# A change to a kernel

A Trainium2 kernel in raw Bass. Each change is traced through the code before it is run; then its result is given, and at the end why.

## The inputs

From the reference program:

~~~python
kernel_name = 'mk_seq_preln_d1_jaxref_r4_b1bb38'
~~~

The reference program's inputs, by name, type and shape:

~~~text
L0_attn_q_x: float32 [4, 2048, 256]
L0_attn_ln1_w: float32 [256]
L0_attn_ln1_b: float32 [256]
L0_attn_wq: float32 [256, 256]
L0_attn_bq: float32 [256]
L0_attn_wk: float32 [256, 256]
L0_attn_bk: float32 [256]
L0_attn_wv: float32 [256, 256]
L0_attn_bv: float32 [256]
L0_attn_wo: float32 [256, 256]
L0_attn_bo: float32 [256]
L0_attn_ln2_w: float32 [256]
L0_attn_ln2_b: float32 [256]
L0_attn_fc_w: float32 [256, 1024]
L0_attn_fc_b: float32 [1024]
L0_attn_proj_w: float32 [1024, 256]
L0_attn_proj_b: float32 [256]
L0_ffn_gate_w: float32 [8, 256]
L0_ffn_gate_b: float32 [8]
L0_ffn_expert_w: float32 [8, 256, 256]
L0_ffn_expert_b: float32 [8, 256]
~~~

## The kernel

This version passes the check below. Parts that the changes do not touch are left out, as marked.

~~~python
import numpy as np
from contextlib import ExitStack
import concourse.bass as bass
from concourse import mybir
BATCH, SEQ, D = 4, 2048, 256
H, HD = 16, 16
MLP = 4 * D
E = 8
TOP = 2
P = 128
NC = D // P
NM = MLP // P
T = 512
SUB = T // P
TILES = BATCH * SEQ // T
PER_BATCH = SEQ // T
RING = 4
XRING = 5
QKRING = 3
X2RING = 1
VRING = 3
SLOTS = 4
NQ = 4
QT = T // NQ
HALF = QT // 2
TB = 2
TA = 2 * TB
BLOCK = TA * H
KG = HALF // (2 * TA)
ROUNDS = 4
TERMS = ((0, 0), (1, 0), (0, 1))
EPS = 1e-5
DEN_EPS = 1e-6
LAG = {"L": -1, "DS": -1, "D1": -1, "X": -1, "DV": -1, "DQ": -1, "DK": -1, "K0": 1, "K1": 1, "VL": 1, "B0": 1, "B8": 1,
       "Y": 2, "YB": 2, "NS0": 2, "NL0": 2, "NS1": 2, "NL1": 2, "N0": 2, "N": 2, "A2": 2, "R": 2, "SA": 2, "H": 2, "J7": 3, "JA": 3, "XS": 4, "J2": 4, "Z": 4, "E": 4,
       "XL": 7, "F1": 7, "F3": 7, "F4": 7, "FX": 7, "F2": 7}
TAIL = ["DV", "DQ", "DK", "A2", "F1", "R", "B0", "F3", "F4", "SA", "H", "B8", "FX", "F2"]
HEAD_TAIL = ["XL", "E", "X", "J7", "JA", "YB", "G", "N", *TAIL]
FULL_TAIL = ["XL", "X", "J7", "JA", "YB", "E", "N", *TAIL]
MERGED = ["L", "XS", "M1", "J2", "Y", "NS0", "M2", "NL0", "K0", "DS", "Z", "M3", "NS1", "D1", "M4", "NL1", "VL", "N0", "K1"]
EARLY = ["L", "M1", "Y", "NS0", "M2", "NL0", "K0", "DS", "M3", "NS1", "D1", "M4", "NL1", "VL", "N0", "K1", "X", "J7", "JA", "YB",
         "N", "DV", "DQ", "A2", "R", "DK", "SA", "B0", "B8", "H"]
def experts(t):
    return [f"F1:{t}", f"F3:{t}", f"F4:{t}", f"FX:{t}"]
def iterations():
    yield 0, ["WV", "DS:0", "L:1", "D1:0", "X:0", "DV:0", "DS:1", "DQ:0", "L:2", "D1:1", "DK:0"]
    yield 1, ["X:1", "K0", "WS", "VL", "DV:1", "DQ:1", "DS:2", "L:3", "DK:1", "D1:2", "B0", "B8", "K1"]
    yield 2, ["K0", "Y", "B1", "NS0", "X:2", "DV:2", "B2", "NL0", "DQ:2", "B3", "NS1", "NL1", "VL", "N0", "K1",
              "DS:3", "D1:3", "DK:2", "YB", "X:3", "DV:3", "N", "DQ:3", "A2", "R", "DK:3", "SA", "B0", "B8", "H"]
    yield 3, EARLY
    for i in range(4, 7):
        yield i, [
            s for t in EARLY for s in {"L": ["L", "XS"], "Y": ["J2", "Y"], "M3": ["Z", "M3"], "YB": ["YB", "E"]}.get(t, [t])]
    for i in range(7, TILES):
        names = MERGED + (HEAD_TAIL if i % PER_BATCH == PER_BATCH - 1 else FULL_TAIL)
        yield i, [s for s in names if i < TILES - 1 or s not in ("L", "DS", "D1", "X", "DV", "DQ", "DK")]
    yield 16, ["XS", "M1", "J2", "Y", "NS0", "M2", "NL0", "K0", "Z", "M3", "NS1", "M4", "NL1", "VL", "N0", "K1", "XL",
               "J7", "JA", "YB", "E", "N", "F1", "F3", "F4", "A2", "R", "SA", "B0", "B8", "H", "FX", "F2"]
    yield 17, ["XS", "M1", "J2", "Y", "NS0", "M2", "NL0", "Z", "M3", "NS1", "M4", "NL1", "N0", "XL",
               "J7", "JA", "YB", "E", "N", "F1", "F3", "F4", "A2", "R", "SA", "H", "FX", "F2"]
    yield 18, ["XS", "C1", "J2", "C2", "Z", "C3", "C4", "XL:11", "J7", "JA", "E", "XS:15", "J2:15", "F1:11", "Z:15", "F3:11",
               "F4:11", "FX:11", "E:15", "F2:11", "G:15", "XL:12"]
    yield 19, experts(12)
    for t in range(13, TILES):
        yield t + 7, [f"F1:{t}", f"F2:{t - 1}", f"XL:{t}", *experts(t)[1:]]
    yield 23, ["F2:15"]
def of_round(r):
    return "BC" if r[0] == "M" else r[0], int(r[1]) - 1
def rounds(name):
    out = {}
    for r in range(ROUNDS):
        c, b = {
            "pw_full0": (1, 0), "pw_free0": (1, 0), "pw_full1": (1, 0), "pw_free1": (1, 0), "rest_ready": (2, 0),
            "sa_full0": (0, r % 2 == 0), "sa_free0": (0, r % 2 == 0), "sa_full1": (0, r % 2 == 0), "sa_free1": (0, r % 2 == 0),
            "sc_full": (0, r == 1), "sc_free": (0, r == 1),
        }[name]
        out.update({f"B{r + 1}": int(b), f"C{r + 1}": int(c), f"M{r + 1}": int(b) + int(c)})
    return out
INC = {
    "sa_full0": {"X": 1, "DV": 1, "DK": 1, **rounds("sa_full0")}, "sa_free0": {"X": 1, "DV": 1, "DK": 1, **rounds("sa_free0")},
    "sa_full1": {"X": 1, "DV": 1, "DK": 1, **rounds("sa_full1")}, "sa_free1": {"X": 1, "DV": 1, "DK": 1, **rounds("sa_free1")},
    "sb_full0": {"E": 1, "A2": 1}, "sb_free0": {"E": 1, "A2": 1}, "sb_full1": {"E": 1, "A2": 1}, "sb_free1": {"E": 1, "A2": 1},
    "pw_full0": {"WV": 1, "WS": 1, "DQ": 1, "F1": 1, "H": 1, "G": 1, **rounds("pw_full0")},
    "pw_free0": {"WV": 1, "WS": 1, "DQ": 1, "F1": 1, "H": 1, "G": 1, **rounds("pw_free0")},
    "pw_full1": {"DQ": 1, "F1": 1, "H": 1, **rounds("pw_full1")},
    "pw_free1": {"DQ": 1, "F1": 1, "H": 1, **rounds("pw_free1")},
    "sc_full": {"B8": 1, **rounds("sc_full")}, "sc_free": {"B8": 1, **rounds("sc_free")},
    "pj_full0": {"J7": 1, "F3": 1, "F2": 1}, "pj_free0": {"JA": 1, "F3": 1, "F2": 1},
    "pj_full1": {"J7": 1, "F3": 1, "F2": 1}, "pj_free1": {"JA": 1, "F3": 1, "F2": 1},
    "x_in": {"L": 16},
    "x2_out": {"XS": 16}, "x2_in": {"XL": 16},
    "var_ready": {"DS": 1, "A2": 1}, "rstd_ready": {"DS": 1, "A2": 1},
    "varz_ready": {"J2": 1}, "rstdz_ready": {"J2": 1},
    "xhat_ready": {"D1": 1},
    "f_ready": {"DQ": NC, "DK": NC},
    "q_out": {"DQ": 32}, "k_out": {"DK": 32}, "v_out": {"DV": 16 * 2 * SUB},
    "kq_in0": {"K0": 32 * NQ}, "kq_in1": {"K1": 32 * NQ}, "v_in": {"VL": 32 * TA},
    "nd_out": {"NS0": 16, "NS1": 16}, "num_in0": {"NL0": 48}, "num_in1": {"NL1": 48},
    "attnT_ready": {"N": 1},
    "y_ready": {"Y": 1}, "yb_ready": {"YB": 1}, "s_ready": {"P": 1, "SA": 1},
    "h_ready": {"R": 1}, "rest_ready": rounds("rest_ready"), "h_round": {"H": NC},
    "z_ready": {"Z": 1},
    "bv_ready": {"WV": 1}, "v_ready": {"DV": 2}, "pool_ready": {"G": 1}, "logit_ready": {"G": 1}, "gexp_ready": {"G": 1}, "gate_ready": {"G": 1},
    "acc_ready": {"P": 1, "F1": 2, "F4": 2},
    "out_stored": {"P": 16, "F2": 16},
    "dve_chain": {"N0": 2, "N": 3, "DS": 2, "A2": 2, "J2": 2, "G": 13},
    "xw_in": {"P": 16, "FX": 32 * E}, "x_mm": {"P": 1, "FX": 2 * E}, "x_ge": {"P": 1, "FX": 2 * E},
    "x_sum": {"P": 1, "FX": 2 * E},
    "choice_ready": {"G": 1}, "chosen_in": {"P": 16, "G": 64},
    "pool_chain": {"YB": 1},
}
PARTS = {"DQ": (0, NC), "DK": (NC, 2 * NC)}
class Place:
    def __init__(self, name, i, base, names):
        self.stage, _, t = name.partition(":")
        self.i, self.base = i, base
        self.t = int(t) if t else i - LAG[self.stage] if self.stage in LAG else None
        self.sum_pending = self.stage in ("F1", "F2") and names[0].startswith("F1") and names[1].startswith("F2")
    def at(self, name, more=0):
        return self.base[name] + more
def walk(run):
    base = {name: by.get("P", 0) for name, by in INC.items()}
    for i, names in iterations():
        for name in names:
            place = Place(name, i, base, names)
            run(place)
            base = {sem: value + INC[sem].get(place.stage, 0) for sem, value in base.items()}
def build(nc, x, wqkv, wo, fcw, pjw, gw, ew, eb, cols, rows, ident_d, mask_d, out):
    f32 = mybir.dt.float32
    f32r = mybir.dt.float32r
    ALU = mybir.AluOpType
    ACT = mybir.ActivationFunctionType
    AX = mybir.AxisListType.X
    ctx = ExitStack()
    with ctx:
        def sb(name, shape, dt=f32):
            return ctx.enter_context(nc.sbuf_tensor(name, shape, dt))
        def sem(name):
            return ctx.enter_context(nc.semaphore(name))
        w_qkv = sb("w_qkv", [P, 3, NC, D])
# ... lines 141 to 146 left out
        NCOL = 4 * NC + 3 * NC + NM
# ... lines 148 to 174 left out
        xhT = sb("xhT", [P, NC, T])
# ... lines 176 to 178 left out
        feat_v = sb("feat_v", [P, SUB, D])
# ... lines 180 to 187 left out
        bv = sb("bv", [P, D])
# ... lines 189 to 206 left out
        choice_i = ctx.enter_context(nc.sbuf_tensor("choice_i", [P, 4], mybir.dt.int32))
        ps = ctx.enter_context(nc.psum_tensor("ps", [P, NQ, 512], f32))
        sa, sb2 = [ps[:, n] for n in range(2)], [ps[:, 2 + n] for n in range(2)]
        pw = [ctx.enter_context(nc.psum_tensor(f"pw{n}", [P, 512], f32))[:, :] for n in range(2)]
        pj = [ctx.enter_context(nc.psum_tensor(f"pj{n}", [P, 512], f32)) for n in range(2)]
        qk_dram = [nc.dram_tensor(f"scratch_{n}", (QKRING, 4 * NQ, D, HALF // 2), f32, kind="Internal").ap() for n in "qk"]
        x2_dram = nc.dram_tensor("scratch_x2", (TILES, P, SUB, D), f32, kind="Internal").ap()
        v_dram = nc.dram_tensor("scratch_v", (VRING, T, D), f32, kind="Internal").ap()
        nd_dram = nc.dram_tensor("scratch_nd", (NQ, 2 * HD, H, QT), f32, kind="Internal").ap()
        S = {name: sem(name) for name in INC}
# ... lines 217 to 225 left out
        def waiter(eng):
            def wait(name, value):
                if value > 0:
                    eng.wait_ge(S[name], value)
            return wait
        def qk_bank(j):
            return (pw[j], f"pw_full{j}") if j < NC else (sa[j % NC], f"sa_full{j % NC}")
        def more_chosen(eng):
            return eng.value_load(choice_i[0:1, TOP:TOP + 1], min_val=0, max_val=1)
        @block.sync
        def _(sp):
# ... lines 237 to 244 left out
            def run(p):
# ... lines 246 to 249 left out
                    sp.dma_start(x_sb[:, p.t % XRING], x_t[p.t]).then_inc(S["x_in"], 16)
                if p.stage == "XS":
                    for u in range(2):
                        wait(f"pj_free{u}", at(f"pj_free{u}"))
                    sp.dma_start(x2_dram[p.t], x2_sb[:, p.t % X2RING]).then_inc(S["x2_out"], 16)
                if p.stage == "XL":
                    wait("x2_out", at("x2_out"))
                    wait("out_stored", at("out_stored"))
                    sp.dma_start(out_sb[:, :, :], x2_dram[p.t]).then_inc(S["x2_in"], 16)
                if p.stage == "DV":
                    wait("v_in", at("v_in", -INC["v_in"]["VL"]))
                    dst = v_dram[p.t % VRING].rearrange("(s b k g) d -> s b g k d", s=SUB, b=2, k=KG)
                    for s in range(SUB):
                        wait("v_ready", at("v_ready", s // 2 + 1))
                        for b in range(2):
                            sp.dma_start(dst[s, b], feat_v[P // 2 * b:P // 2 * (b + 1), s]).then_inc(S["v_out"], 16)
                if p.stage in ("DQ", "DK"):
                    for n, c in ((0, "q"),) if p.stage == "DQ" else ((1, "k"),):
                        for m in range(NC):
                            wait("f_ready", at("f_ready", m + 1))
                            sp.dma_start(qk_dram[n][p.t % QKRING].rearrange("u (c p) t -> c p u t", p=P)[m],
                                         fqk[:, NC * n + m].rearrange("p (u t) -> p u t", t=HALF // 2)
                                         ).then_inc(S[f"{c}_out"], 16)
                if p.stage == "VL":
                    wait("v_out", at("v_out"))
                    for v in range(2):
                        wait(f"sa_full{v}", at(f"sa_full{v}"))
                    if p.t == 0:
                        sp.wait_ge(const_done, 2)
# ... lines 279 to 282 left out
                if p.stage in ("K0", "K1"):
# ... lines 284 to 287 left out
                    for n, dst in ((0, qd), (1, kd)):
                        src = qk_dram[n][p.t % QKRING].rearrange("(j b v) (d h) t -> j b d v (h t)", b=2, v=2, h=H)
                        for j in range(NQ):
                            sp.dma_start(dst[32 * j:32 * j + HD, half].rearrange("p (v x) -> p v x", v=2), src[j, half]).then_inc(S[f"kq_in{half}"], 16)
                if p.stage in ("NS0", "NS1", "NL0", "NL1"):
                    half = int(p.stage[2])
                    part = slice(HALF * half, HALF * (half + 1))
                if p.stage in ("NS0", "NS1"):
                    for u in range(2):
                        wait(f"sa_free{u}", at(f"sa_free{u}"))
                    sp.dma_start(nd_dram.rearrange("j e h t -> (j e) h t")[:, :, part], ot[:, :, part]).then_inc(S["nd_out"], 16)
                if p.stage in ("NL0", "NL1"):
                    wait("attnT_ready", at("attnT_ready"))
                    wait("nd_out", at("nd_out"))
                    for c, dst in ((0, num[:, 0]), (1, num[:, 1]), (2, den)):
                        src = nd_dram[:, P // H * c:P // H * (c + 1)].rearrange("j e h t -> (e h) j t")
                        sp.dma_start(dst.rearrange("p (j t) -> p j t", j=NQ)[:, :, part], src[:, :, part]).then_inc(S[f"num_in{half}"], 16)
                if p.stage == "FX":
                    wait("choice_ready", at("choice_ready"))
# ... lines 307 to 319 left out
            walk(run)
            sp.wait_ge(S["out_stored"], 16 * (TILES + 1))
        @block.gpsimd
        def _(pool):
            wait = waiter(pool)
            nc.gpsimd.memset(mhalf[:, :], -0.5).then_inc(const_done, 1)
            nc.gpsimd.memset(vb[:, :, :], 1.0).then_inc(const_done, 1)
            nc.gpsimd.memset(held_act[:, :], 0.0).then_inc(const_done, 1)
            nc.gpsimd.memset(zero[:, :], 0.0).then_inc(const_done, 1)
            for j in range(NQ):
                nc.gpsimd.memset(den_eps[32 * j:32 * (j + 1)], DEN_EPS).then_inc(const_done, 1)
                pool.wait_ge(const_done, 5 + 2 * j)
                nc.gpsimd.memset(den_eps[32 * j:32 * j + HD], 0.0).then_inc(const_done, 1)
            pool.wait_ge(const_done, 4 + 2 * NQ)
            pool.wait_ge(w_in[3], 16)
            pool.sem_inc(S["s_ready"], 1)
            pool.sem_inc(S["acc_ready"], 1)
# ... lines 337 to 340 left out
            pool.sem_inc(S["chosen_in"], 16)
            def rows_of(lo):
                return row[:, lo:lo + D].unsqueeze(1).broadcast_to([P, SUB, D])
            def run(p):
                at = p.at
                if p.stage == "DS":
                    wait("var_ready", at("var_ready", 1))
                    nc.gpsimd.tensor_tensor(rs1[:, p.t % RING], var2[:, :, :],
                                            mhalf[:, :].rearrange("p (a s) -> p a s", a=2), ALU.pow).then_inc(S["rstd_ready"], 1)
                if p.stage == "DV":
                    wait("pw_free0", INC["pw_free0"]["WV"])
                    for u in range(2):
                        wait(f"sa_free{u}", at(f"sa_free{u}", 1))
                        half = feat_v[:, 2 * u:2 * u + 2]
                        nc.gpsimd.tensor_tensor(half, half, bv[:, :].unsqueeze(1).broadcast_to([P, 2, D]),
                                                ALU.add).then_inc(S["v_ready"], 1)
                if p.stage == "YB":
                    wait("y_ready", at("y_ready"))
                    for u in range(2):
                        wait(f"pj_free{u}", at(f"pj_free{u}"))
                    nc.gpsimd.tensor_tensor(x1[:, :, :], x1[:, :, :], rows_of(0), ALU.add).then_inc(S["yb_ready"], 1)
                    slot = x_sb[:, p.t % XRING]
                    nc.gpsimd.tensor_tensor(slot, slot, rows_of(D), ALU.add).then_inc(S["pool_chain"], 1)
                if p.stage == "A2":
                    wait("var_ready", at("var_ready", 1))
                    nc.gpsimd.tensor_tensor(rs[:, :], var2[:, 0], mhalf[:, 0:SUB], ALU.pow).then_inc(S["rstd_ready"], 1)
                if p.stage == "SA":
                    slot = x_sb[:, p.t % XRING]
                    wait("h_ready", at("h_ready"))
                    wait("acc_ready", at("acc_ready"))
                    wait("pool_chain", at("pool_chain"))
                    pool.sem_inc(held, 1)
                    nc.gpsimd.tensor_tensor(slot, slot, x1[:, :, :], ALU.add).then_inc(S["s_ready"], 1)
                if p.stage == "J2":
                    wait("varz_ready", at("varz_ready", 1))
                    nc.gpsimd.tensor_tensor(rsz[:, :], varz[:, :], mhalf[:, 0:SUB], ALU.pow).then_inc(S["rstdz_ready"], 1)
            walk(run)
        @block.scalar
        def _(act):
# ... lines 380 to 382 left out
            def run(p):
                at = p.at
                if p.stage == "X":
                    wait("rest_ready", at("rest_ready"))
                    wait("acc_ready", at("acc_ready"))
                    for c in range(NC):
                        wait(f"sa_full{c}", at(f"sa_full{c}", 1))
                        nc.scalar.activation(xhT[:, c], sa[c], ACT.Identity, scale=ln1w[:, c:c + 1],
                                             bias=ln1b[:, c:c + 1]).then_inc(S[f"sa_free{c}"], 1)
                if p.stage == "DV":
                    nc.scalar.activation(held_act[:, 1:2], held_act[:, 0:1], ACT.Exp)
                    wait("acc_ready", at("acc_ready"))
                    wait("v_out", at("v_out"))
                    for u in range(2):
                        wait(f"sa_full{u}", at(f"sa_full{u}", 1))
                        nc.scalar.activation(feat_v[:, 2 * u:2 * u + 2].rearrange("p s d -> p (s d)"), sa[u],
                                             ACT.Identity).then_inc(S[f"sa_free{u}"], 1)
                if p.stage in ("DQ", "DK"):
                    for j in range(*PARTS[p.stage]):
                        bank, full = qk_bank(j)
                        wait(full, at(full, 1))
                        wait("f_ready", at("f_ready", j % NC - 1))
                        nc.scalar.activation(expb[:, j % 2], bank[:, :], ACT.Exp, bias=b_qkv[:, j:j + 1])
                        nc.scalar.activation(relub[:, j % 2], bank[:, :], ACT.Relu,
                                             bias=b_qkv[:, j:j + 1]).then_inc(S[full.replace("full", "free")], 1)
                if p.stage == "H":
                    for c in range(NC):
                        wait(f"pw_full{c}", at(f"pw_full{c}", 1))
                        nc.scalar.activation(hT[:, 0, c], pw[c][:, :], ACT.Identity).then_inc(S["h_round"], 1)
                if p.stage[0] in "BCM" and p.stage not in ("B0", "B8"):
                    parts, r = of_round(p.stage)
                    for u in range(2):
                        if "C" in parts:
                            m = 2 * r + u
                            wait(f"pw_full{u}", at(f"pw_full{u}", 1))
                            if m == 0:
                                wait("acc_ready", at("acc_ready"))
                            wait("rest_ready", at("rest_ready", u - 1 if r else 0))
                            nc.scalar.activation(gelub[:, u], pw[u], ACT.Gelu, bias=b_fc[:, m:m + 1])
                            nc.scalar.activation(hidden[:, m % SLOTS, 0], pw[u], ACT.Gelu,
                                                 bias=b_fc[:, m:m + 1]).then_inc(S[f"pw_free{u}"], 1)
                        if "B" in parts and r % 2 == 0 and u == int(r == 0):
                            dst = ot[:, :, :].rearrange("p h (b v a k) -> p b v k h a", b=2, v=2, k=KG)
                            for v in range(2):
                                wait(f"sa_full{v}", at(f"sa_full{v}", 1))
                                src = sa[v].rearrange("p (k h a) -> p k h a", k=KG, h=H)
                                nc.scalar.activation(dst[:, r // 2, v], src, ACT.Identity,
                                                     bias=den_eps[:, :]).then_inc(S[f"sa_free{v}"], 1)
                if p.stage == "E":
                    for c in range(NC):
                        wait(f"sb_full{c}", at(f"sb_full{c}", 1))
                        nc.scalar.activation(zT[:, p.t % RING, c], sb2[c], ACT.Identity,
                                             accum_out=pooled[:, c, bass.ds(p.t % RING, 1)]).then_inc(S[f"sb_free{c}"], 1)
                if p.stage == "G":
                    wait("logit_ready", at("logit_ready", 1))
                    nc.scalar.activation(g8[:, EXP], g8[:, SHIFTED], ACT.Exp).then_inc(S["gexp_ready"], 1)
                    wait("acc_ready", at("acc_ready"))
                    wait("x_sum", at("x_sum"))
                    wait("choice_ready", at("choice_ready", 1))
# ... lines 442 to 446 left out
                if p.stage in ("F1", "F3"):
# ... lines 448 to 450 left out
                    if e == 0:
                        wait("v_out", at("v_out"))
                    wait("chosen_in", at("chosen_in"))
                    wait("acc_ready", at("acc_ready", -NC * e))
                    for m in range(NC):
                        name, bank = (("pw", pw[m]), ("pj", pj[m][:, :]))[e]
# ... lines 457 to 459 left out
                if p.stage == "FX":
                    more = more_chosen(act)
                    with act.If(more > 0):
                        wait("acc_ready", at("acc_ready"))
                        wait("v_out", at("v_out"))
                        with act.Fori(0, E) as e:
                            for m in range(NC):
# ... lines 467 to 473 left out
        def _(dve):
            wait = waiter(dve)
            def run(p):
                at = p.at
                links = [0]
                def link(ins):
                    links[0] += 1
                    ins.then_inc(S["dve_chain"], 1)
                    wait("dve_chain", at("dve_chain", links[0]))
                def transposed(*banks):
                    for name in banks:
                        wait(name, at(name))
                def hold():
                    nc.vector.memset(held_at[:, :], 0.0)
                def stats(src, into):
                    hold()
                    for s in range(SUB):
                        last = nc.vector.bn_stats(stat[:, s], src[:, s])
                    link(last)
                    hold()
                    for s in range(SUB):
                        last = nc.vector.bn_aggr(into[:, s], stat[:, s])
                    link(last)
                def normed(dst, src, mean, rstd):
                    for s in range(SUB):
                        last = nc.vector.tensor_scalar(dst[:, s], src[:, s], mean(s), rstd(s), ALU.subtract, ALU.mult)
                    return last
# ... lines 501 to 504 left out
                if p.stage == "DS":
# ... lines 506 to 510 left out
                    nc.vector.tensor_scalar(var2[:, 0], mv[:, :, 1], 1.0 + EPS, EPS * EPS, ALU.mult, ALU.add)
                    nc.vector.tensor_scalar(var2[:, 1], mv[:, :, 1], EPS, None, ALU.add).then_inc(S["var_ready"], 1)
                if p.stage == "D1":
                    wait("rstd_ready", at("rstd_ready"))
                    transposed("sa_full0", "sa_full1")
                    normed(xhat, x_sb[:, slot], lambda s: m1[:, s, 0:1], lambda s: r1[:, 0, s:s + 1]).then_inc(S["xhat_ready"], 1)
                if p.stage == "WV":
                    dve.wait_ge(w_in[1], 16)
                    for c in range(NC):
                        last = nc.vector.tensor_copy(pb128[:, c], b_qkv[:, 2 * NC + c:2 * NC + c + 1].broadcast_to([P, P]))
                    last.then_inc(S["bv_ready"], 1)
                    wait("pw_full0", at("pw_full0", 1))
                    nc.vector.tensor_copy(bv[:, :], pw[0][:, 0:D]).then_inc(S["pw_free0"], 1)
                if p.stage == "WS":
                    dve.wait_ge(w_in[1], 16)
                    wait("pw_full0", at("pw_full0", 1))
                    nc.vector.tensor_tensor(b_fc, b_fc, pw[0][:, 0:NM], ALU.add).then_inc(S["pw_free0"], 1)
                    for c in range(NC):
                        last = nc.vector.tensor_scalar(w_fc32[:, c], w_fc32[:, c], ln2w[:, c:c + 1], None, ALU.mult)
                    last.then_inc(fold_done, 1)
                    dve.wait_ge(fold_done, 1)
                    dve.wait_ge(w_in[3], 16)
                    dve.wait_ge(w_in[4], 16)
# ... lines 534 to 539 left out
                if p.stage in ("DQ", "DK"):
                    c = p.stage[1].lower()
                    wait(f"{c}_out", at(f"{c}_out"))
                    for j in range(*PARTS[p.stage]):
# ... lines 544 to 546 left out
                        nc.vector.scalar_tensor_tensor(fqk[:, j], expb[:, j % 2], 1.0, relub[:, j % 2],
                                                       ALU.min, ALU.add).then_inc(S["f_ready"], 1)
                def masked():
                    wait("sc_full", at("sc_full", 1))
                    for j in range(NQ):
                        last = nc.vector.tensor_tensor(am[:, j].rearrange("p (k n) -> p k n", n=BLOCK),
                                                       ps[:, j].rearrange("p (k n) -> p k n", n=BLOCK),
                                                       mask[:, 0:BLOCK].unsqueeze(1).broadcast_to([P, KG, BLOCK]), ALU.mult)
                    last.then_inc(S["sc_free"], 1)
                if p.stage == "B8":
                    masked()
# ... lines 558 to 567 left out
                if p.stage == "H":
                    for c in range(NC):
                        wait("h_round", at("h_round", c + 1))
                        nc.vector.tensor_tensor(hT[:, 1, c], pw[c][:, :], hT[:, 0, c].bitcast(f32),
                                                ALU.subtract).then_inc(S[f"pw_free{c}"], 1)
                def divided(half):
                    def part(tile):
                        return tile.rearrange("p c (j b t) -> p c j b t", j=NQ, b=2)[:, :, :, half]
                    d = part(nd[:, NC:NC + 1])[:, 0]
                    wait(f"num_in{half}", at(f"num_in{half}"))
                    link(nc.vector.reciprocal(d, d))
                    for c in range(NC):
                        n = part(num)[:, c]
                        last = nc.vector.tensor_tensor(n, n, d, ALU.mult)
                    link(last)
# ... lines 583 to 592 left out
                if p.stage == "A2":
                    wait("yb_ready", at("yb_ready"))
                    for u in range(2):
                        wait(f"sb_full{u}", at(f"sb_full{u}", 1))
                        o = x1[:, 2 * u:2 * u + 2].rearrange("p s d -> p (s d)")
                        nc.vector.tensor_tensor(o, o, sb2[u], ALU.add).then_inc(S[f"sb_free{u}"], 1)
                    for u in range(2):
                        wait(f"sb_free{u}", at(f"sb_free{u}", 1))
                    stats(x1, mv)
                    nc.vector.tensor_scalar(var2[:, 0], mv[:, :, 1], EPS, None, ALU.add).then_inc(S["var_ready"], 1)
                if p.stage == "R":
                    wait("rstd_ready", at("rstd_ready"))
                    normed(hn, x1, lambda s: mv[:, s, 0:1], lambda s: rs[:, s:s + 1]).then_inc(S["h_ready"], 1)
                if p.stage == "JA":
# ... lines 607 to 610 left out
                    for u in range(2):
                        wait(f"pj_full{u}", at(f"pj_full{u}"))
                        nc.vector.tensor_tensor(x2[:, 2 * u:2 * u + 2], pj[u][:, :].rearrange("p (s d) -> p s d", d=D),
                                                x_sb[:, p.t % XRING, 2 * u:2 * u + 2], ALU.add).then_inc(S[f"pj_free{u}"], 1)
                if p.stage == "J2":
                    x2 = x2_sb[:, p.t % X2RING]
# ... lines 617 to 625 left out
                if p.stage == "G":
# ... lines 627 to 637 left out
                    nc.vector.tensor_scalar(g8[:, SHIFTED], g8[:, LOGIT], g8[:, TOP8, 0:1], None,
                                            ALU.subtract).then_inc(S["logit_ready"], 1)
                    link(nc.vector.tensor_scalar(g8[:, CHOSEN], g8[:, LOGIT], g8[:, TOP8, 1:2], None, ALU.is_ge))
                    link(nc.vector.tensor_tensor(g8[:, RANK], g8[:, CHOSEN], row[:, 2 * D + E:2 * D + 2 * E], ALU.mult))
# ... lines 642 to 648 left out
                    nc.vector.tensor_copy(choice_i[:, 0:3], choice[:, 0:3]).then_inc(S["choice_ready"], 1)
                    wait("gexp_ready", at("gexp_ready", 1))
                    link(nc.vector.tensor_tensor(g8[:, EXP], g8[:, EXP], g8[:, CHOSEN], ALU.mult))
                    link(nc.vector.reduce_sum(gs[:, 2:3], g8[:, EXP], AX))
# ... lines 653 to 659 left out
                    link(last)
                    nc.vector.reduce_sum(gtop[:, :], g8[:, ONE:ONE + TOP], AX).then_inc(S["gate_ready"], 1)
                if p.stage == "F1":
                    wait("gate_ready", at("gate_ready"))
                    for u in range(2):
                        wait(f"pj_full{u}", at(f"pj_full{u}", int(p.sum_pending)))
                    for m in range(NC):
                        wait(f"pw_free{m}", at(f"pw_free{m}", 1))
                        nc.vector.tensor_scalar(acc[:, m], ge[:, m], gtop[:, 0:1], None, ALU.mult).then_inc(S["acc_ready"], 1)
                if p.stage == "F4":
                    for m in range(NC):
                        wait(f"pj_free{m}", at(f"pj_free{m}"))
                        wait("acc_ready", at("acc_ready", m))
                        nc.vector.scalar_tensor_tensor(acc[:, m], ge3[:, m], gtop[:, 1:2], acc[:, m],
                                                       ALU.mult, ALU.add).then_inc(S["acc_ready"], 1)
                if p.stage == "FX":
                    more = more_chosen(dve)
                    with dve.If(more > 0):
                        with dve.Fori(0, E) as e:
                            for m in range(NC):
                                dve.wait_ge(S["x_ge"], at("x_ge", 2 * e + m + 1))
                                nc.vector.scalar_tensor_tensor(acc[:, m], ge[:, m], g8[:, REST, bass.ds(e, 1)], acc[:, m],
                                                               ALU.mult, ALU.add).then_inc(S["x_sum"], 1)
                    with dve.Else():
                        dve.sem_inc(S["x_sum"], 2 * E)
                if p.stage == "F2":
                    wait("x2_in", at("x2_in"))
                    for u in range(2):
                        wait(f"pj_full{u}", at(f"pj_full{u}", 1))
                        o = out_sb[:, 2 * u:2 * u + 2]
                        nc.vector.tensor_tensor(o, pj[u][:, :].rearrange("p (s d) -> p s d", d=D), o,
                                                ALU.add).then_inc(S[f"pj_free{u}"], 1)
            walk(run)
        @block.tensor
        def _(pe):
# ... lines 695 to 698 left out
            def run(p):
                at = p.at
                def empty(name, *more):
                    for c in range(2):
                        wait(f"{name}_free{c}", at(f"{name}_free{c}", *more))
                def transposed(bank, src, c):
                    for s in range(SUB):
                        last = nc.tensor.transpose(bank[:, P * s:P * (s + 1)], src[:, s, P * c:P * (c + 1)], ident[:, :])
                    return last
                def transposes(name, banks, src):
                    for c in range(NC):
                        wait(f"{name}_free{c}", at(f"{name}_free{c}"))
                        transposed(banks[c], src, c).then_inc(S[f"{name}_full{c}"], 1)
                def expert(bank, w, m):
                    for c in range(NC):
                        last = nc.tensor.matmul(bank, w[:, c, P * m:P * (m + 1)], zT[:, p.t % RING, c],
                                                start=(c == 0), stop=(c == NC - 1))
                    return last
                if p.stage == "WS":
                    for n in range(5, 9):
                        pe.wait_ge(w_in[n], 16)
                    wait("pw_free0", at("pw_free0"))
                    for n in range(NM):
                        for c in range(NC):
                            last = nc.tensor.matmul(pw[0][:, n:n + 1], w_fc32[:, c, P * n:P * (n + 1)], ln2b[:, c:c + 1],
                                                    start=(c == 0), stop=(c == NC - 1))
                    last.then_inc(S["pw_full0"], 1)
                if p.stage == "WV":
                    wait("bv_ready", at("bv_ready", 1))
                    for c in range(NC):
                        last = nc.tensor.matmul(pw[0][:, P * c:P * (c + 1)], pb128[:, c], ident[:, :], start=True, stop=True)
                    last.then_inc(S["pw_full0"], 1)
                if p.stage == "X":
                    wait("xhat_ready", at("xhat_ready"))
                    transposes("sa", sa, xhat)
                    features_copied[:] = [at(f"sa_free{c}", 1) for c in range(NC)]
                if p.stage in ("DV", "DQ", "DK"):
                    if p.t == 0 and p.stage == "DV":
                        pe.wait_ge(w_in[2], 16)
                    for c in range(NC):
                        wait(f"sa_free{c}", features_copied[c])
                if p.stage == "DV":
                    for u in range(2):
                        wait(f"sa_free{u}", at(f"sa_free{u}"))
                        for s in range(2):
                            for c in range(NC):
                                last = nc.tensor.matmul(sa[u][:, D * s:D * (s + 1)], xhT[:, c, P * (2 * u + s):P * (2 * u + s + 1)], w_qkv[:, 2, c],
                                                        start=(c == 0), stop=(c == NC - 1))
                        last.then_inc(S[f"sa_full{u}"], 1)
                if p.stage in PARTS:
                    for j in range(*PARTS[p.stage]):
                        bank, full = qk_bank(j)
                        free = full.replace("full", "free")
                        wait(free, at(free))
                        for c in range(NC):
                            last = nc.tensor.matmul(bank, w_qkv[:, j // NC, c, P * (j % NC):P * (j % NC + 1)],
                                                    xhT[:, c], start=(c == 0), stop=(c == NC - 1))
                        last.then_inc(S[full], 1)
                def scores(b, part):
                    wait("sc_free", at("sc_free"))
                    for k in range(KG // 2 * part, KG // 2 * (part + 1)):
                        for v in range(2):
                            for j in range(NQ):
                                rows = slice(32 * j, 32 * j + HD)
                                cols = slice(BLOCK * KG * v + k, BLOCK * KG * (v + 1), KG)
                                last = nc.tensor.matmul(ps[BLOCK * v:BLOCK * (v + 1), j, BLOCK * k:BLOCK * (k + 1)],
                                                        kd[rows, b, cols], qd[rows, b, cols], start=True, stop=True)
                    if part:
                        last.then_inc(S["sc_full"], 1)
                def weighted(b):
                    wait("sc_free", at("sc_free"))
                    for k in range(KG):
                        for v in range(2):
                            rows = slice(BLOCK * v, BLOCK * (v + 1))
                            cols = slice(BLOCK * k, BLOCK * (k + 1))
                            for j in range(NQ):
                                last = nc.tensor.matmul(sa[v][32 * j:32 * j + 32, cols], vb[rows, KG * (2 * j + b) + k],
                                                        am[rows, j, cols], start=True, stop=True)
                            if k == KG - 1:
                                last.then_inc(S[f"sa_full{v}"], 1)
                def down(m):
                    for u in range(2):
# ... lines 781 to 791 left out
                def up(m):
                    bank = m % 2
                    wait(f"pw_free{bank}", at(f"pw_free{bank}"))
                    if m == 0:
                        wait("h_round", at("h_round"))
                        for c in range(NC):
                            wait(f"pw_free{c}", at(f"pw_free{c}"))
                    order = [(a, b, c) for a, cb in ((0, (0, 1)), (1, (0,))) for c in range(NC) for b in cb]
                    for n, (a, b, c) in enumerate(order):
                        last = nc.tensor.matmul(pw[bank], w_fc[:, b, c, P * m:P * (m + 1)], hT[:, a, c],
                                                start=(n == 0), stop=(n == len(order) - 1))
                    last.then_inc(S[f"pw_full{bank}"], 1)
# ... lines 804 to 807 left out
                    scores(0, 0)
                elif p.stage == "B8":
                    scores(0, 1)
                elif p.stage[0] in "BCM" and p.stage not in ("B0", "B8"):
                    parts, r = of_round(p.stage)
                    if "C" in parts:
                        up(2 * r)
                    if "B" in parts and r == 1:
                        empty("sa")
                        wait("kq_in1", at("kq_in1"))
                        scores(1, 0)
                    if "C" in parts and r:
                        wait("rest_ready", at("rest_ready"))
                        down(2 * r - 1)
                    if "B" in parts and r == 1:
                        scores(1, 1)
                    if "B" in parts and r == 2:
                        weighted(1)
                    if "C" in parts:
# ... lines 827 to 839 left out
                if p.stage == "A2":
# ... lines 841 to 843 left out
                    for u in range(2):
                        wait(f"sb_free{u}", at(f"sb_free{u}"))
                        for s in range(2):
                            for c in range(NC):
                                lo = P * (2 * u + s)
                                for n, (a, b) in enumerate(TERMS):
                                    last = nc.tensor.matmul(sb2[u][:, D * s:D * (s + 1)], attnT[:, a, c, lo:lo + P],
                                                            w_o[:, b, c], start=(c == 0 and n == 0),
                                                            stop=(c == NC - 1 and n == len(TERMS) - 1))
                        last.then_inc(S[f"sb_full{u}"], 1)
                if p.stage == "H":
                    wait("h_ready", at("h_ready"))
# ... lines 856 to 859 left out
                if p.stage == "G":
                    wait("pool_ready", at("pool_ready", 1))
                    wait("pw_free0", at("pw_free0"))
                    for c in range(NC):
                        last = nc.tensor.matmul(pw[0][:, 0:E], pb128[:, c], w_g[:, c], start=(c == 0), stop=(c == NC - 1))
# ... lines 865 to 884 left out
                if p.stage == "F2":
                    wait("acc_ready", at("acc_ready", -NC if p.sum_pending else 0))
                    for u in range(2):
                        wait(f"pj_free{u}", at(f"pj_free{u}"))
# ... lines 889 to 895 left out
def kernel(**inputs):
# ... lines 897 to 899 left out
    def chunks(w):
        return np.moveaxis(w.reshape(-1, P, *w.shape[1:]), 1, 0)
    def heads_inner(w):
        return np.swapaxes(w.reshape(*w.shape[:-1], H, HD), -1, -2).reshape(w.shape)
    arrays = {
# ... lines 905 to 914 left out
        "rows": np.tile(np.concatenate([get["attn_bo"], get["attn_proj_b"], get["ffn_gate_b"],
# ... lines 916 to 921 left out
    for name, a in arrays.items():
        a = np.ascontiguousarray(a)
        maps[f"in_{name}"] = a
        args.append(nc.dram_tensor(f"in_{name}", a.shape, mybir.dt.from_np(a.dtype), kind="ExternalInput").ap())
    out = nc.dram_tensor("out", (BATCH * SEQ, D), mybir.dt.float32, kind="ExternalOutput").ap()
# ... lines 927 to 930 left out
~~~

## The check

Each version is built for the chip and then run in the instruction-level simulator with its race detector on. The run must end, and the outputs must be finite and agree with the reference within bounds. A version can fail by a data race, a semaphore race, a deadlock, NaN or inf, wrong values, a read of memory that it has not written, or a refusal by the build. The simulator fills memory that was never written with NaN and refuses most reads of bytes that still belong to an earlier tile.

## Change 1, to the kernel above

~~~diff
--- before.py
+++ after.py
@@ -31,29 +31,29 @@
 TERMS = ((0, 0), (1, 0), (0, 1))
 EPS = 1e-5
 DEN_EPS = 1e-6
-LAG = {"L": -1, "DS": -1, "D1": -1, "X": -1, "DV": -1, "DQ": -1, "DK": -1, "K0": 1, "K1": 1, "VL": 1, "B0": 1, "B8": 1,
+LAG = {"L": -1, "DS": -1, "D1": -1, "X": -1, "DV": -1, "VS": -1, "DQ": -1, "DK": -1, "K0": 1, "K1": 1, "VL": 1, "B0": 1, "B8": 1,
        "Y": 2, "YB": 2, "NS0": 2, "NL0": 2, "NS1": 2, "NL1": 2, "N0": 2, "N": 2, "A2": 2, "R": 2, "SA": 2, "H": 2, "J7": 3, "JA": 3, "XS": 4, "J2": 4, "Z": 4, "E": 4,
        "XL": 7, "F1": 7, "F3": 7, "F4": 7, "FX": 7, "F2": 7}
-TAIL = ["DV", "DQ", "DK", "A2", "F1", "R", "B0", "F3", "F4", "SA", "H", "B8", "FX", "F2"]
+TAIL = ["DV", "VS", "DQ", "DK", "A2", "F1", "R", "B0", "F3", "F4", "SA", "H", "B8", "FX", "F2"]
 HEAD_TAIL = ["XL", "E", "X", "J7", "JA", "YB", "G", "N", *TAIL]
 FULL_TAIL = ["XL", "X", "J7", "JA", "YB", "E", "N", *TAIL]
 MERGED = ["L", "XS", "M1", "J2", "Y", "NS0", "M2", "NL0", "K0", "DS", "Z", "M3", "NS1", "D1", "M4", "NL1", "VL", "N0", "K1"]
 EARLY = ["L", "M1", "Y", "NS0", "M2", "NL0", "K0", "DS", "M3", "NS1", "D1", "M4", "NL1", "VL", "N0", "K1", "X", "J7", "JA", "YB",
-         "N", "DV", "DQ", "A2", "R", "DK", "SA", "B0", "B8", "H"]
+         "N", "DV", "VS", "DQ", "A2", "R", "DK", "SA", "B0", "B8", "H"]
 def experts(t):
     return [f"F1:{t}", f"F3:{t}", f"F4:{t}", f"FX:{t}"]
 def iterations():
-    yield 0, ["WV", "DS:0", "L:1", "D1:0", "X:0", "DV:0", "DS:1", "DQ:0", "L:2", "D1:1", "DK:0"]
-    yield 1, ["X:1", "K0", "WS", "VL", "DV:1", "DQ:1", "DS:2", "L:3", "DK:1", "D1:2", "B0", "B8", "K1"]
-    yield 2, ["K0", "Y", "B1", "NS0", "X:2", "DV:2", "B2", "NL0", "DQ:2", "B3", "NS1", "NL1", "VL", "N0", "K1",
-              "DS:3", "D1:3", "DK:2", "YB", "X:3", "DV:3", "N", "DQ:3", "A2", "R", "DK:3", "SA", "B0", "B8", "H"]
+    yield 0, ["WV", "DS:0", "L:1", "D1:0", "X:0", "DV:0", "VS:0", "DS:1", "DQ:0", "L:2", "D1:1", "DK:0"]
+    yield 1, ["X:1", "K0", "VL", "K1", "DV:1", "L:3", "DQ:1", "DS:2", "VS:1", "DK:1", "D1:2", "B0", "B8"]
+    yield 2, ["X:2", "DV:2", "Y", "B1", "NS0", "DQ:2", "B2", "NL0", "WS", "DS:3", "D1:3", "B3", "NS1", "N0", "DK:2", "K0", "NL1",
+              "VS:2", "X:3", "DV:3", "YB", "N", "VL", "VS:3", "DQ:3", "A2", "R", "K1", "DK:3", "SA", "B0", "B8", "H"]
     yield 3, EARLY
     for i in range(4, 7):
         yield i, [
             s for t in EARLY for s in {"L": ["L", "XS"], "Y": ["J2", "Y"], "M3": ["Z", "M3"], "YB": ["YB", "E"]}.get(t, [t])]
     for i in range(7, TILES):
         names = MERGED + (HEAD_TAIL if i % PER_BATCH == PER_BATCH - 1 else FULL_TAIL)
-        yield i, [s for s in names if i < TILES - 1 or s not in ("L", "DS", "D1", "X", "DV", "DQ", "DK")]
+        yield i, [s for s in names if i < TILES - 1 or s not in ("L", "DS", "D1", "X", "DV", "VS", "DQ", "DK")]
     yield 16, ["XS", "M1", "J2", "Y", "NS0", "M2", "NL0", "K0", "Z", "M3", "NS1", "M4", "NL1", "VL", "N0", "K1", "XL",
                "J7", "JA", "YB", "E", "N", "F1", "F3", "F4", "A2", "R", "SA", "B0", "B8", "H", "FX", "F2"]
     yield 17, ["XS", "M1", "J2", "Y", "NS0", "M2", "NL0", "Z", "M3", "NS1", "M4", "NL1", "N0", "XL",
@@ -77,9 +77,9 @@
         out.update({f"B{r + 1}": int(b), f"C{r + 1}": int(c), f"M{r + 1}": int(b) + int(c)})
     return out
 INC = {
-    "sa_full0": {"X": 1, "DV": 1, "DK": 1, **rounds("sa_full0")}, "sa_free0": {"X": 1, "DV": 1, "DK": 1, **rounds("sa_free0")},
-    "sa_full1": {"X": 1, "DV": 1, "DK": 1, **rounds("sa_full1")}, "sa_free1": {"X": 1, "DV": 1, "DK": 1, **rounds("sa_free1")},
-    "sb_full0": {"E": 1, "A2": 1}, "sb_free0": {"E": 1, "A2": 1}, "sb_full1": {"E": 1, "A2": 1}, "sb_free1": {"E": 1, "A2": 1},
+    "sa_full0": {"X": 1, "DK": 1, **rounds("sa_full0")}, "sa_free0": {"X": 1, "DK": 1, **rounds("sa_free0")},
+    "sa_full1": {"X": 1, "DK": 1, **rounds("sa_full1")}, "sa_free1": {"X": 1, "DK": 1, **rounds("sa_free1")},
+    "sb_full0": {"DV": 1, "E": 1, "A2": 1}, "sb_free0": {"DV": 1, "E": 1, "A2": 1}, "sb_full1": {"DV": 1, "E": 1, "A2": 1}, "sb_free1": {"DV": 1, "E": 1, "A2": 1},
     "pw_full0": {"WV": 1, "WS": 1, "DQ": 1, "F1": 1, "H": 1, "G": 1, **rounds("pw_full0")},
     "pw_free0": {"WV": 1, "WS": 1, "DQ": 1, "F1": 1, "H": 1, "G": 1, **rounds("pw_free0")},
     "pw_full1": {"DQ": 1, "F1": 1, "H": 1, **rounds("pw_full1")},
@@ -93,14 +93,14 @@
     "varz_ready": {"J2": 1}, "rstdz_ready": {"J2": 1},
     "xhat_ready": {"D1": 1},
     "f_ready": {"DQ": NC, "DK": NC},
-    "q_out": {"DQ": 32}, "k_out": {"DK": 32}, "v_out": {"DV": 16 * 2 * SUB},
+    "q_out": {"DQ": 32}, "k_out": {"DK": 32}, "v_out": {"VS": 16 * 2 * SUB},
     "kq_in0": {"K0": 32 * NQ}, "kq_in1": {"K1": 32 * NQ}, "v_in": {"VL": 32 * TA},
     "nd_out": {"NS0": 16, "NS1": 16}, "num_in0": {"NL0": 48}, "num_in1": {"NL1": 48},
     "attnT_ready": {"N": 1},
     "y_ready": {"Y": 1}, "yb_ready": {"YB": 1}, "s_ready": {"P": 1, "SA": 1},
     "h_ready": {"R": 1}, "rest_ready": rounds("rest_ready"), "h_round": {"H": NC},
     "z_ready": {"Z": 1},
-    "bv_ready": {"WV": 1}, "v_ready": {"DV": 2}, "pool_ready": {"G": 1}, "logit_ready": {"G": 1}, "gexp_ready": {"G": 1}, "gate_ready": {"G": 1},
+    "bv_ready": {"WV": 1},  "pool_ready": {"G": 1}, "logit_ready": {"G": 1}, "gexp_ready": {"G": 1}, "gate_ready": {"G": 1},
     "acc_ready": {"P": 1, "F1": 2, "F4": 2},
     "out_stored": {"P": 16, "F2": 16},
     "dve_chain": {"N0": 2, "N": 3, "DS": 2, "A2": 2, "J2": 2, "G": 13},
@@ -256,11 +256,11 @@
                     wait("x2_out", at("x2_out"))
                     wait("out_stored", at("out_stored"))
                     sp.dma_start(out_sb[:, :, :], x2_dram[p.t]).then_inc(S["x2_in"], 16)
-                if p.stage == "DV":
+                if p.stage == "VS":
                     wait("v_in", at("v_in", -INC["v_in"]["VL"]))
                     dst = v_dram[p.t % VRING].rearrange("(s b k g) d -> s b g k d", s=SUB, b=2, k=KG)
                     for s in range(SUB):
-                        wait("v_ready", at("v_ready", s // 2 + 1))
+                        wait(f"sb_free{s // 2}", at(f"sb_free{s // 2}"))
                         for b in range(2):
                             sp.dma_start(dst[s, b], feat_v[P // 2 * b:P // 2 * (b + 1), s]).then_inc(S["v_out"], 16)
                 if p.stage in ("DQ", "DK"):
@@ -347,13 +347,6 @@
                     wait("var_ready", at("var_ready", 1))
                     nc.gpsimd.tensor_tensor(rs1[:, p.t % RING], var2[:, :, :],
                                             mhalf[:, :].rearrange("p (a s) -> p a s", a=2), ALU.pow).then_inc(S["rstd_ready"], 1)
-                if p.stage == "DV":
-                    wait("pw_free0", INC["pw_free0"]["WV"])
-                    for u in range(2):
-                        wait(f"sa_free{u}", at(f"sa_free{u}", 1))
-                        half = feat_v[:, 2 * u:2 * u + 2]
-                        nc.gpsimd.tensor_tensor(half, half, bv[:, :].unsqueeze(1).broadcast_to([P, 2, D]),
-                                                ALU.add).then_inc(S["v_ready"], 1)
                 if p.stage == "YB":
                     wait("y_ready", at("y_ready"))
                     for u in range(2):
@@ -391,12 +384,6 @@
                                              bias=ln1b[:, c:c + 1]).then_inc(S[f"sa_free{c}"], 1)
                 if p.stage == "DV":
                     nc.scalar.activation(held_act[:, 1:2], held_act[:, 0:1], ACT.Exp)
-                    wait("acc_ready", at("acc_ready"))
-                    wait("v_out", at("v_out"))
-                    for u in range(2):
-                        wait(f"sa_full{u}", at(f"sa_full{u}", 1))
-                        nc.scalar.activation(feat_v[:, 2 * u:2 * u + 2].rearrange("p s d -> p (s d)"), sa[u],
-                                             ACT.Identity).then_inc(S[f"sa_free{u}"], 1)
                 if p.stage in ("DQ", "DK"):
                     for j in range(*PARTS[p.stage]):
                         bank, full = qk_bank(j)
@@ -521,6 +508,14 @@
                     last.then_inc(S["bv_ready"], 1)
                     wait("pw_full0", at("pw_full0", 1))
                     nc.vector.tensor_copy(bv[:, :], pw[0][:, 0:D]).then_inc(S["pw_free0"], 1)
+                if p.stage == "DV":
+                    wait("acc_ready", at("acc_ready"))
+                    wait("v_out", at("v_out"))
+                    for u in range(2):
+                        wait(f"sb_full{u}", at(f"sb_full{u}", 1))
+                        nc.vector.tensor_tensor(feat_v[:, 2 * u:2 * u + 2], sb2[u].rearrange("p (s d) -> p s d", d=D),
+                                                bv[:, :].unsqueeze(1).broadcast_to([P, 2, D]),
+                                                ALU.add).then_inc(S[f"sb_free{u}"], 1)
                 if p.stage == "WS":
                     dve.wait_ge(w_in[1], 16)
                     wait("pw_full0", at("pw_full0", 1))
@@ -730,6 +725,7 @@
                     last.then_inc(S["pw_full0"], 1)
                 if p.stage == "X":
                     wait("xhat_ready", at("xhat_ready"))
+                    wait("sc_free", at("sc_free"))
                     transposes("sa", sa, xhat)
                     features_copied[:] = [at(f"sa_free{c}", 1) for c in range(NC)]
                 if p.stage in ("DV", "DQ", "DK"):
@@ -739,12 +735,12 @@
                         wait(f"sa_free{c}", features_copied[c])
                 if p.stage == "DV":
                     for u in range(2):
-                        wait(f"sa_free{u}", at(f"sa_free{u}"))
+                        wait(f"sb_free{u}", at(f"sb_free{u}"))
                         for s in range(2):
                             for c in range(NC):
-                                last = nc.tensor.matmul(sa[u][:, D * s:D * (s + 1)], xhT[:, c, P * (2 * u + s):P * (2 * u + s + 1)], w_qkv[:, 2, c],
+                                last = nc.tensor.matmul(sb2[u][:, D * s:D * (s + 1)], xhT[:, c, P * (2 * u + s):P * (2 * u + s + 1)], w_qkv[:, 2, c],
                                                         start=(c == 0), stop=(c == NC - 1))
-                        last.then_inc(S[f"sa_full{u}"], 1)
+                        last.then_inc(S[f"sb_full{u}"], 1)
                 if p.stage in PARTS:
                     for j in range(*PARTS[p.stage]):
                         bank, full = qk_bank(j)
@@ -814,6 +810,7 @@
                         up(2 * r)
                     if "B" in parts and r == 1:
                         empty("sa")
+                        empty("sb")
                         wait("kq_in1", at("kq_in1"))
                         scores(1, 0)
                     if "C" in parts and r:
~~~

### Trace

1. The diff, in order.
 - `LAG`, `TAIL`, `EARLY` and the skip list gain stage `VS` at lag -1, right after `DV`.
 - `iterations()`: trips 0, 1 and 2 are rewritten. `WS` moves from trip 1 (before `B0`, `B8`) to trip 2. K0, K1, VL, X:2, DV:2 and NL1 change place.
 - `INC`: DV leaves `sa_full/free` and joins `sb_full/free`. `v_out` counts on VS. `v_ready` goes.
 - SP: the v store moves to VS and waits on `sb_free`.
 - Pool: the `bv` add goes, with waits on `pw_free0`, `sa_free`.
 - ACT: the `feat_v` copy goes, with waits on `acc_ready`, `v_out`, `sa_full`.
 - DVE: a new DV add reads `sb2[u]` and `bv` and writes `feat_v`.
 - PE: X gains a `sc_free` wait, DV targets `sb2`, and round r == 1 gains `empty("sb")`.

2. Is the new DVE operand set legal? `tensor_tensor` has one PSUM input (`sb2[u]`, 512 fp32, one bank) and one SBUF input. The Trainium skill's PSUM page allows one PSUM tensor input on VectorE. Shapes are [P,2,256] on all three. Legal.

3. Does DVE's read of `bv` follow its write? `nc.vector.tensor_copy(bv[:, :], ...)` is in WV, trip 0. DS:0 follows on DVE, and `link(last)` waits twice on completion of later DVE instructions, before DV:0. With a strict FIFO engine those completions lie after the copy's. The lost Pool wait `INC["pw_free0"]["WV"]` is not needed.

4. Bank use of `sb2`, which is `ps[:, 2..3]` and also holds scores. DV:1 in trip 1 precedes B0. B0's waits lie in the left-out lines. A2 precedes B0 in `TAIL` on the same banks, so those lines already face this hazard, but their text is unseen. DV:2 in trip 2 follows B8: X:2 now has `wait("sc_free", at("sc_free"))`, value 1 after B8, so `masked()` has read all four banks before X:2 or DV:2 writes. DV:2 then B2: `empty("sb")` waits for DVE's read before `scores(1, 0)`. DV:3 follows B3, whose `weighted(1)` waits for `sc_free`, and X:3 waits again. Ordered.

5. `feat_v` lifetime. DV:0 waits `v_out` 0; VS:0 stores, +128. DV:1 waits 128. DV:2 waits 256 after VS:1. VS:2 precedes DV:3, which waits 384. In steady trips VS directly follows DV. VS waits for `sb_free{s//2}` at its base, which already contains DV's increment, and no E or A2 stands between DV and VS in trips 1 or 2. ACT F1 with e == 0 waits `v_out` after VS in `TAIL`. Those values hold.

6. `v_dram` ring of 3. VS:3 writes slot 0 after two VL stages (256), and waits 256 - 128 = 128. Could the second VL's increments meet that early? The second VL waits for `sa_full` including B1 and B3, whose matmuls read `vb` from the first VL; the `v_in` wait on PE is not printed, but that order is unchanged in kind. A middle trip, i = 7: VS:8 reuses tile 5's slot, VLs through tile 6 are issued, and the wait covers tile 5. Trip 15 drops VS with DV.

7. What did ACT's removed waits also guard? `acc_ready` is waited in X just before, with no F stage between, so the value is equal. `sa_full` showed that PE had read `xhT`; the next X on ACT waits for transposes that PE issues after DK, and the tensor engine page says matmuls complete in order. Nothing lost.

8. K0 and K1. Trip 1 loads tile 0 after DQ:0 and DK:0, with K1 now before DQ:1. Trip 2 K0 follows B2 and DK:2, and K1 follows DQ:3; both load slot 1 while DQ:3 and DK:3 write slot 0. Slot 0's readers finished before B2's scores (`wait("kq_in1", ...)`), which `masked()` and then `f_ready` follow on DVE. Ordered. NL1 after N0 is harmless: N0 uses half 0 only.

9. The moved WS. Its DVE part holds `dve.wait_ge(w_in[1], 16)`, `dve.wait_ge(w_in[3], 16)`, `dve.wait_ge(w_in[4], 16)`, and, through `pw_full0`, PE's `for n in range(5, 9): pe.wait_ge(w_in[n], 16)`. Which readers between the old place and the new one lean on them? In trip 1, DVE runs DV:1, DQ:1, DS:2, DK:1, D1:2 and B8. B8 calls `masked()`, which reads `mask[:, 0:BLOCK]`, a loaded input (`mask_d`). `masked()` itself waits only for `sc_full`. `up()` and `w_o` have first readers in trip 2 (A2) and trip 3, after WS.

10. Which load semaphore carries `mask`? The load lines are left out. The printed waits narrow it: 1 goes with the columns (`b_qkv`), 2 with `w_qkv` (PE at DV:0), 3 with the rows (Pool waits for it before `rows_of`). Indices 5 to 8 are waited by PE before its weight matmuls. Index 4 is waited on only by DVE among the printed lines, beside the rows, and DVE's own remaining input is the mask. In the old order trip 1's B8 was covered by WS for every one of 3 to 8.

11. What covers B8 in trip 1 now? DVE has 1 by its own wait in WV, 2 through PE's DV:0 and `sb_full`, 3 through Pool's `rstd_ready`, and presumably the identity's through PE. None of these is a wait for 4 through 8. The DMA page says issue order does not give completion order. So if `mask` is on 4, or any of 5 to 8, trip 1's `masked()` may read bytes whose DMA nothing orders before it. Late in simulated time the values would be there, so this shows as a race, not as NaN. A mask load sharing the identity's semaphore, or an unseen wait in B0's or another preamble's lines, would close it.

12. Does `w_fc32` stay intact until trip 2? Its storage is left out, so an alias with `am`, `ot` or `num` cannot be excluded or claimed. PE and DVE take WS at the same place in the walk, and DQ:2 has released `pw0`; no cycle arises.

13. Weighing. Banks, rings and counts for the DV move hold, and no deadlock is found. The weak place is WS leaving trip 1: it took the load waits in front of B8's first `mask` read with it, and the printed index uses point to `w_in[4]` as the mask. The forecast is a data race between the mask load and `masked()` in trip 1, with a remaining chance that an unseen line orders it.

Verdict before the run: it fails with a data race (chance of passing: 42 in 100).

### Result

The version passed the check. It also gave the right result on a Trainium2 chip.

## Why change 1 passed

A near version failed with a data race:

~~~text
PsumBankConflict: PSUM bank conflict (core 0): PE WRITE(ps) and the earlier DVE READ(ps) both use PSUM bank 0, partitions 0-31, and nothing orders them: the earlier instruction is DVE instruction #67 and engine PE is only synchronized with DVE instructions through #66.
Prior Instruction I-4396 : DVE TensorTensor wait:S[sc_full]>=1 out=[dt.float32@am_set:[[2048, 128], [1, 512]]] in=[dt.float32@ps_set:[[2048, 128], [1, 512]], dt.float32@mask_set:[[64, 128], [0, 8], [1, 64]]] op=AluOpType.mult 
[cut]
~~~

From that version to this one:

~~~diff
--- before.py
+++ after.py
@@ -726,4 +726,5 @@
                 if p.stage == "X":
                     wait("xhat_ready", at("xhat_ready"))
+                    wait("sc_free", at("sc_free"))
                     transposes("sa", sa, xhat)
                     features_copied[:] = [at(f"sa_free{c}", 1) for c in range(NC)]
~~~

The place that broke in the near version is `X:2`, which now opens trip 2, straight after trip 1's `"B0", "B8"`. The scores occupy all four banks of `ps`, and `masked()` on DVE reads them. `transposes("sa", sa, xhat)` then writes `ps` banks 0 and 1.

Its own `wait(f"{name}_free{c}", ...)` does not cover that read. `masked()` increments `sc_free`, while `sa_free` counts only evacuations of the `sa` tiles. The added line `wait("sc_free", at("sc_free"))` does cover it: one `B8` has passed, so its value is 1.

The near version differs by that line alone. Its message names a PE write to `ps`, bank 0, against the DVE multiply waiting on `sc_full` >= 1, the first `masked()`, with PE synchronized only through DVE #66 and the read being #67.

In the kernel before the change, `"B1"` stood between `B8` and `"X:2"`. `weighted` begins with `wait("sc_free", ...)`; the call for round 1 is not printed, so that protection is likely.

The same wait, earlier on PE's in-order path, also protects `DV:2`, which now writes `sb2`, banks 2 and 3. The deciding rule, that a PE write to a bank needs an order after another engine's read there, comes from the message and the Trainium skill's PSUM page.

The trace in hindsight. Step 11 went wrong. Step 10 says of index 4 that "DVE's own remaining input is the mask", and step 11 turned this into a race between the mask load and `masked()` in trip 1. The mapping was assumed, not traced.

The printed code ties nothing to it: `dve.wait_ge(w_in[4], 16)` stands in WS after the `w_fc32` fold and the waits for `fold_done` and `w_in[3]`, a stage of weight preparation whose printed lines read no mask. The only index DVE itself waits for outside WS in the printed lines is `w_in[1]`, in WV, and an order through that or another earlier wait was never ruled out. The run reports no unordered mask read.

Step 13 then ranked this guess above step 4, which had traced the real hazard with the right value, 1, and closed it by the right line. Step 4 did not say why `sa_free` is insufficient or that `"B1"` used to come first. The recounts in steps 5, 6 and 8 hold.

To carry over. When a reorder puts a PE write to shared PSUM banks ahead of the stage that used to wait for the banks' last reader, check for a wait on that reader's own semaphore. A load-semaphore index with no printed tie to a buffer is not evidence of a race.
